# A change to a kernel

A Trainium2 kernel in raw Bass. Each change is traced through the code before it is run; then its result is given, and at the end why.

## The inputs

From the reference program:

~~~python
kernel_name = 'mk_decoder_preln_d1_seqx_r8_20c5a9'
~~~

The reference program's inputs, by name, type and shape:

~~~text
x: float32 [8, 128, 128]
ctx_1024: float32 [8, 128, 128]
L0_attn_Wq: float32 [128, 128]
L0_attn_Wk: float32 [128, 128]
L0_attn_Wv: float32 [128, 128]
L0_attn_Wo: float32 [128, 128]
L0_attn_log_c: float32 []
L0_attn_log_beta: float32 []
L0_xattn_igate_kernel: float32 [384, 4]
L0_xattn_igate_bias: float32 [4]
L0_xattn_fgate_kernel: float32 [384, 4]
L0_xattn_fgate_bias: float32 [4]
L0_xattn_outnorm_scale: float32 [128]
L0_ffn_router_w: float32 [8, 128]
L0_ffn_gate_w: float32 [8, 128, 256]
L0_ffn_gate_b: float32 [8, 256]
L0_ffn_up_w: float32 [8, 128, 256]
L0_ffn_up_b: float32 [8, 256]
L0_ffn_down_w: float32 [8, 256, 128]
L0_ffn_down_b: float32 [8, 128]
~~~

## The kernel

This version passes the check below. Parts that the changes do not touch are left out, as marked.

~~~python
import numpy as np
import concourse.bass as bass
from concourse import mybir
from contextlib import ExitStack
B, S, D = 8, 128, 128
NT = B * S
H, DH = 16, 8
XH, XD = 4, 32
E, F, FC = 8, 256, 2
CB = 4
NCH = B // CB
CT = CB * S
PB = 2
NP = B // PB
PT_ = PB * S
ACT_AT = {(13, 1): [("front", 0, 0)], (14, 2): [("front", 0, 2)], (14, 6): [("front", 0, 3)], (16, 2): [("rows", 0)],
          (17, 5): [("rows", 1), ("rows", 2), ("rows", 3)], (17, 6): [("front", 0, 4)],
          (20, 4): [("back", 0, 0), ("back", 0, 1), ("front", 1, 0), ("back", 0, 2), ("front", 1, 2)],
          (20, 5): [("front", 1, 3), ("back", 0, 6), ("front", 1, 4), ("rows", 4)],
          (21, 1): [("back", 0, 7), ("rows", 5), ("back", 0, 8), ("rows", 6), ("rows", 7)],
          (24, 2): [("back", 1, 0)], (29, 1): [("back", 1, 6)], (30, 1): [("back", 1, 7)], (31, 2): [("back", 1, 8)]}
DVE_AT = {(8, 3): [("stat", 0)], (12, 1): [("stat", 1)], (12, 4): [("stat", 2)], (13, 3): [("stat", 3)],
# ... lines 23 to 33 left out
PE_AT = {(13, 5): [("front", 0, 1)], (14, 1): [("front", 0, 2)], (14, 5): [("front", 0, 3)],
# ... lines 35 to 41 left out
POOL_BLOCKS = 2
WAIT_BIAS = 10
HALF = S // 2
NU = 2 * B
M0 = NU + 6
WS = 3
LOWS = 2 * NCH
UW = 768
SLOTS = 8
LN_EPS, ATT_EPS, HEAD_EPS = 1e-5, 1e-8, 1e-6
FAR = 1e30
C_ID = 0
C_BLK = 128
C_CM = 256
C_NSEL = 320
C_COL = C_NSEL
(K_ONE, K_C, K_G1, K_G2, K_M3, K_M36, K_EPS, K_SEPS, K_R8, K_HALF, K_1, K_HEPS, K_EPSB) = range(13)
C_IOTA = C_COL + 16
C_TOT = C_IOTA + CB * E
B_ID = 0
B_SEL = 128
B_SEL2 = B_SEL + 8
B_MASK = B_SEL2 + 2 * S
B_SLOT = B_MASK + S
B_HEAD = B_SLOT + 2
B_NSEL = B_HEAD + XH
B_TOT = B_NSEL + CB
LN_SHIFT = float(np.exp(2 * (0.693 - 0.25)))
def constants():
# ... lines 71 to 90 left out
    c[:, C_IOTA:] = np.tile(np.arange(E), CB)[None, :]
# ... lines 92 to 108 left out
def head_rows():
    p = np.arange(128)
    return (8 * (p // 32 % 2) + 2 * (p % 4) + p // 64) * DH + p // 4 % DH
def stack_rows():
    r = np.zeros((128, 4, PT_), np.float32)
    row = np.arange(128)
    r[(row // DH % SLOTS == 6) & (row % DH >= 3) & (row % DH < 6)] = 1.0
    return r.astype(mybir.dt.np(mybir.dt.bfloat16))
def decoder_layer(nc, x, ctx, ctx_t, wq_t, wk_t, wv_t, wo_t, log_c, log_beta, gates_k, gates_b,
# ... lines 118 to 121 left out
    ALU, ACT, AX = mybir.AluOpType, mybir.ActivationFunctionType, mybir.AxisListType
    es = ExitStack()
    with es:
        def sb(name, shape, dt=fp32):
            return es.enter_context(nc.sbuf_tensor(name, shape, dt))
        def over(old, shape, dt=fp32, at=0):
            n = int(np.prod(shape[1:]))
            axes = " ".join("abcd"[:len(shape) - 1])
            flat = old[0:shape[0], at:at + n]
            flat = flat if dt == fp32 else flat.bitcast(dt)
            return flat.rearrange(f"p ({axes}) -> p {axes}", **dict(zip("abcd", shape[1:])))
        def sem(name):
            return es.enter_context(nc.semaphore(name))
        q_dram = nc.dram_tensor("q_split", [NP, SLOTS, 2, 2, DH, 4, PT_], bf16, kind="Internal").ap()
        k_dram = nc.dram_tensor("k_split", [NP, SLOTS, 2, 2, DH, 4, PT_], bf16, kind="Internal").ap()
        n_dram = nc.dram_tensor("n_split", [NP, 2, 2, DH, 4, PT_], bf16, kind="Internal").ap()
# ... lines 138 to 141 left out
        headblk = cf[:, C_BLK:C_BLK + 128]
# ... lines 143 to 174 left out
        qk_sq = over(proj_mem, [128, 2, CT], at=2 * CT)
        wn = over(proj_mem, [128, 2, CT], at=4 * CT)
        r1 = over(proj_mem, [128, 2, CT], at=6 * CT)
# ... lines 178 to 181 left out
        split_mem = sb("split_mem", [128, NCH * SLOTS * CT])
        split = [split_mem[:, n * SLOTS * CT:(n + 1) * SLOTS * CT].bitcast(bf16)
                 .rearrange("p (s n t) -> p s n t", s=2, n=SLOTS) for n in range(NCH)]
# ... lines 185 to 187 left out
        sk_, sn_ = ([sb(f"{n}{k}", [128, 4, PT_], bf16) for k in range(2)] for n in ("stk", "stn"))
        sq_ = [sb(f"stq{k}", [128, 8 * PB, 2, HALF], bf16) for k in range(2)]
# ... lines 190 to 242 left out
        P1 = es.enter_context(nc.psum_tensor("P1", [128, 2, 512], fp32))
        P2 = es.enter_context(nc.psum_tensor("P2", [128, 2, 512], fp32))
        P3 = es.enter_context(nc.psum_tensor("P3", [128, 2, 512], fp32))
        PO = es.enter_context(nc.psum_tensor("PO", [128, 512], fp32))
        PM = es.enter_context(nc.psum_tensor("PM", [128, 512], fp32))
        names = ("cf_in par_in cb_in wqkv_in misc_in ctx_in exp_in stack0 out_done qsplit_done "
                 "q0_stored k0_stored n0_stored mv0_done mv1_done mv2_done r0_done xn_done tr_full xT_done v_full nrm_full hi_done "
                 "sq_done v_done wn_done split_b split_c split_done low_done par_a coef_done init_done chain_a "
                 "chain_d chain_p d2_full n1_full e2_done l1_done sqn_done wt_done lp_done ds_done pT_done "
                 "shift_done oT_done ge_done da_done sel_done prod_done dist_done nm_done o_copied o_done "
                 "x1_done gt_done causal_done nmT_full t_full pv_done oT_full wo_full g_full pre_done l1p_done "
                 "lf_done cs_full aT_done ar_full rm_done rx_done rt_full em_done enm_done ex_full dT_done cT_done hs_done hq_done hr_done lg_full "
                 "lg_done re_done rexp_done wts_done wT_full wT_done bias_full acc_done xhl_done w_ready "
# ... lines 256 to 258 left out
        sm = {n: sem(n) for n in names}
        x_in = [sem(f"x_in{c}") for c in range(NCH)]
        stored = [sem(f"stored{p}") for p in range(NP)]
        stack_in = [sem(f"stack_in{k}") for k in range(2)]
        block = es.enter_context(nc.Block())
        class At:
            def __init__(self, i, k):
                self.i, self.k = i, k
            def __add__(self, d):
                return At(self.i, self.k + d)
            def __sub__(self, d):
                return At(self.i, self.k - d)
            def there(self):
                return self.i is not None or 0 <= self.k < NU
            def n(self, more=0):
                v = self.k + more
                if self.i is None:
                    return v if v > 0 else None
                assert v > 0, "a wait on a register stays above zero"
                return self.i * 4 + v
            def batch(self, more=0):
                v = 2 * (self.k // 4) + (self.k % 2) + more
                if self.i is None:
                    return v
                assert v > 0, "a wait on a register stays above zero"
                return self.i * 2 + v
            def ends_batch(self):
                return self.k % 4 >= 2 and self.there()
        def wait(eng, name, n):
            if n is None or (isinstance(n, int) and n <= 0):
                return
            eng.wait_ge(sm[name], n)
        def pass_waits(eng):
            eng.sem_inc(sm["passed"], 1)
        def steps(step, first, last):
            for s in range(first, last + 1):
                step(At(None, s))
        def linker(eng, name):
            count = [0]
            def link(ins):
                count[0] += 1
                ins.then_inc(sm[name], 1)
                eng.wait_ge(sm[name], count[0])
            return link
        NO = {(k, c): 2 * k + c for k in range(3) for c in range(NCH)}
        MV = ("mv0_done", "mv1_done", "mv2_done")
        def chunk(t, c):
            return t[:, c * CB:(c + 1) * CB, :]
        def tok(t, c, b=None):
            return t[:, c * CT:(c + 1) * CT] if b is None else t[:, c * CT + b * S:c * CT + (b + 1) * S]
        def wide(t, *shape):
            return t.broadcast_to(list(shape))
        def load_stack(sp, bp, k, first=False):
            n = bass.ds(bp, 1)
            half = [slice(j * HALF, (j + 1) * HALF) for j in range(2)]
            if first:
                sp.wait_ge(sm["q0_stored"], 48)
            for j in range(2):
                q = q_dram[n, :, j, k].rearrange("a s d g (m t) -> (a s) d (g m) t", t=HALF)
                sp.dma_start(sq_[k][half[j], :, j, :], q).then_inc(stack_in[k], 16)
            if first:
                sp.wait_ge(sm["k0_stored"], 32)
            for j in range(2):
                sp.dma_start(sk_[k][half[j], :, :], k_dram[n, :, j, k].rearrange("a s d g t -> (a s) d (g t)")).then_inc(stack_in[k], 16)
            if first:
                sp.wait_ge(sm["n0_stored"], 16)
            for j in range(2):
                last = slice(j * HALF + HALF - DH, (j + 1) * HALF)
                sp.dma_start(sn_[k][last, :, :], n_dram[n, j, k].rearrange("a d g t -> (a d) (g t)")).then_inc(stack_in[k], 16)
        def front_banks(c):
            return (P1[:, 0, :], P1[:, 1, :]) if c == 0 else (P3[:, 0, :], P3[:, 1, :])
        def rows_bank(c):
            return PM[:, :] if c == 0 else P3[:, 0, :]
        def exp_bank(m):
            return P1[:, m % 2, :] if m < CB else P3[:, 0, :]
        def qk_bank(m):
            return P2[:, 0, :] if m < CB else PM[:, :]
        def cross_bank(m):
            return P2[:, 1, :] if m < CB else P3[:, 1, :]
        def back_banks(c):
            return (P1[:, 0, :], P1[:, 1, :]) if c == 0 else (P3[:, 0, :], P3[:, 1, :])
        def router_banks(c):
            return (PO[:, :], PO[:, :]) if c == 0 else (P3[:, 0, :], P3[:, 1, :])
        def y_bank(z, b):
            if z < 2 * E - 1:
                return PO[:, b * D:(b + 1) * D]
            return (PM[:, 0:D], P3[:, 0, 0:D], P3[:, 1, 0:D], PO[:, 0:D])[b]
        @block.sync
        def _(sp):
# ... lines 348 to 357 left out
            for k in range(2):
                sp.dma_start(sn_[k][:, :, :], stack_init).then_inc(sm["stack0"], 16)
            sp.dma_start(wo_sb[:, :], wo_t).then_inc(sm["misc_in"], 16)
            sp.dma_start(rw[:, :], router_t).then_inc(sm["misc_in"], 16)
            sp.dma_start(db[:, :], down_b).then_inc(sm["misc_in"], 16)
            sp.dma_start(gub[:, 0, :], gate_b).then_inc(sm["misc_in"], 16)
            sp.dma_start(gub[:, 1, :], up_b).then_inc(sm["misc_in"], 16)
            sp.dma_start(gb[:, :], gates_b.to_broadcast([128, 2 * XH])).then_inc(sm["misc_in"], 16)
            sp.dma_start(scale_row[:, :], norm_scale.to_broadcast([128, D])).then_inc(sm["misc_in"], 16)
            sp.dma_start(wg_raw[:, :, :], gates_k).then_inc(sm["misc_in"], 16)
            sp.dma_start(tri[:, :], const_t).then_inc(sm["misc_in"], 16)
            sp.wait_ge(sm["stack0"], 32)
            def store_slots(to, n, half, slots, done):
                cols = slice(n % 2 * PT_, (n % 2 + 1) * PT_)
                sp.dma_start(to[n, slots].rearrange("s j k d g t -> (j k d g) s t"),
                             split[n // 2][:, half, slots, cols]).then_inc(done, 16)
            def store_norms(n, done):
                cols = slice(n % 2 * PT_, (n % 2 + 1) * PT_)
                sp.dma_start(n_dram[n].rearrange("j k d g t -> (j k d g) t"), nsl[:, n // 2, cols]).then_inc(done, 16)
            def store_all(n):
                sp.wait_ge(sm["low_done"], n // 2 * 2 + 2)
                sp.wait_ge(sm["split_done"], n // 2 + 1)
                store_slots(q_dram, n, 0, slice(0, SLOTS), stored[n])
                store_slots(k_dram, n, 1, slice(0, SLOTS), stored[n])
                store_norms(n, stored[n])
            def next_stack(bp, k):
                sp.wait_ge(sm["d2_full"], bp * 4 + (2 * k - 2))
                sp.wait_ge(sm["n1_full"], bp * 4 + (2 * k - 2))
                load_stack(sp, bp, k)
            sp.wait_ge(sm["low_done"], 1)
            store_slots(q_dram, 0, 0, slice(7, 8), sm["q0_stored"])
            store_slots(q_dram, 0, 0, slice(0, 6), sm["q0_stored"])
            sp.wait_ge(sm["low_done"], 2)
            store_slots(k_dram, 0, 1, slice(0, 7), sm["k0_stored"])
            sp.wait_ge(sm["qsplit_done"], 1)
            store_slots(q_dram, 0, 0, slice(6, 7), sm["q0_stored"])
            sp.wait_ge(sm["split_done"], 1)
            store_slots(k_dram, 0, 1, slice(7, 8), sm["k0_stored"])
            store_norms(0, sm["n0_stored"])
            sp.wait_ge(sm["zeroed"], 1)
            for k in range(2):
                load_stack(sp, 0, k, first=True)
            store_all(1)
            sp.wait_ge(stored[1], 48)
            next_stack(1, 0)
            for n in range(2, NP):
                store_all(n)
            next_stack(1, 1)
# ... lines 406 to 426 left out
        def _(pool):
# ... lines 428 to 438 left out
            pool.memset(ctx1[:, :, :, XD], 1.0).then_inc(sm["init_done"], 1)
            pool.wait_ge(sm["cb_in"], 16)
            for c in range(NCH):
                pool.tensor_copy(split[c][:, 0, 7, :], cb[:, B_SLOT:B_SLOT + 1].to_broadcast([128, CT]))
                pool.tensor_copy(split[c][:, 1, 6, :], cb[:, B_SLOT + 1:B_SLOT + 2].to_broadcast([128, CT]))
            for c in range(NCH):
                for s in range(2):
                    pool.wait_ge(sm["hi_done"], 2 * c + s + 1)
                    others = split[c][:, 0, 1:3, :] if s == 0 else split[c][:, 1, 3:6:2, :]
                    pool.tensor_copy(others, split[c][:, s, s, :].unsqueeze(1).broadcast_to([128, 2, CT]))
                for s in range(2):
                    pool.wait_ge(sm["split_c"], 2 * c + s + 1)
                    first_mid, low = ((3, 5), (2, 0))[s]
                    pool.tensor_tensor(split[c][:, s, low, :], r1[:, s, :], split[c][:, s, first_mid, :],
                                       ALU.subtract).then_inc(sm["low_done"], 1)
            pool.wait_ge(sm["cf_in"], 16)
            def step(s):
# ... lines 456 to 473 left out
            def blocks(c):
                pool.wait_ge(sm["xblk_zero"], 16 * (c + 1))
                pool.wait_ge(sm["xT_done"], NO[1, c] + 1)
                for h in range(XH):
                    r = slice(h * XD, (h + 1) * XD)
                    link(pool.tensor_copy(xblk[c][r, :, h, :], tok(xT, c)[r, :].rearrange("p (b s) -> p b s", b=CB)))
                pool.sem_inc(sm["blk_done"], 1)
# ... lines 481 to 488 left out
            def prepare(z):
                w = wgu[:, z % E, :, :].rearrange("p g f -> p (g f)")
                hi = whi[z % WS][:, :, :].rearrange("p g f -> p (g f)")
                lo = wlo[z % WS][:, :, :].rearrange("p g f -> p (g f)")
                if z >= WS:
                    pool.wait_ge(sm["gu_full"], 2 * (z - WS) + 2)
                pool.tensor_copy(hi, w).then_inc(sm["whi_done"], 1)
                pool.wait_ge(sm["whi_done"], z + 1)
                pass_waits(pool)
                pool.tensor_tensor(lo, w, hi, ALU.subtract).then_inc(sm["w_ready"], 1)
            def add(z):
                pool.wait_ge(sm["y_done"], z + 1)
                if z == 0:
                    pool.wait_ge(sm["acc_done"], 1)
                wait(pool, "added", z)
                pool.tensor_tensor(chunk(acc, 0), chunk(acc, 0), yw[:, :, :], ALU.add).then_inc(sm["added"], 1)
# ... lines 505 to 511 left out
        def _(act):
            link = linker(act, "chain_a")
            A = act.activation
            act.preload_act_table_set("natural_log_exp_and_others")
            def parameters():
                act.wait_ge(sm["cf_in"], 16)
                act.wait_ge(sm["par_in"], 32)
                link(A(par_w[:, 0, :], par[:, :], ACT.Abs))
                link(A(par_w[:, 1, :], par_w[:, 0, :], ACT.Exp, scale=-1.0))
                A(par_w[:, 2, :], par_w[:, 1, :], ACT.Ln, bias=col(K_1)).then_inc(sm["par_ln"], 1)
            def rstd_start(n, var, eps, done, before, store):
                act.wait_ge(sm[before], n)
                link(A(store[0], var, ACT.Ln, bias=eps))
                A(store[1], store[0], ACT.Exp, scale=-0.5).then_inc(sm[done], 1)
            def norm_rstd(k, c):
                n = NO[k, c]
                wait(act, "xn_done", CB * (n - 1))
                rstd_start(CB * (c + 1), mv[:, n % 2, :, 1], eps_col[:, :], "r0_done", MV[k],
                           (rs[:, n % 2, 0, :], rs[:, n % 2, 1, :]))
            def evacuate_xT(n, src, dst):
                act.wait_ge(sm["tr_full"], n + 1)
                A(dst, src, ACT.Copy).then_inc(sm["xT_done"], 1)
            act.wait_ge(sm["init_done"], 1)
            norm_rstd(0, 0)
# ... lines 536 to 538 left out
            for c in range(NCH):
                wait(act, "nrm_full", 2 * c)
                for s in range(2):
                    act.wait_ge(sm["qk_full"], 2 * c + s + 1)
                    sign = 1.0 if s == 0 else -2.0
                    A(split[c][:, s, s, :], P1[:, s, :], ACT.Copy, scale=sign).then_inc(sm["hi_done"], 1)
                    A(qk_sq[:, s, :], P1[:, s, :], ACT.Square).then_inc(sm["sq_done"], 1)
                if c == 0:
                    evacuate_xT(NO[0, 1], PM[:, :], tok(xT, 1))
                act.wait_ge(sm["coef_done"], 1)
                wait(act, "split_done", c)
                for s in range(2):
                    act.wait_ge(sm["nrm_full"], 2 * c + s + 1)
                    bias = {} if s == 0 else {"bias": col(K_C)}
                    A(wn[:, s, :], P2[:, s, :], ACT.Identity, scale=coef[:, :], **bias).then_inc(sm["wn_done"], 1)
                act.wait_ge(sm["v_full"], c + 1)
                act.wait_ge(sm["init_done"], 2)
                for k in range(2):
                    va = vab[:, c * CB:(c + 1) * CB, k, 0:72].rearrange("p b (h n) -> p b h n", n=DH + 1)
                    A(va[:, :, :, 0:DH], P3[:, 0, :].rearrange("p (b k h n) -> p b k h n", b=CB, k=2, h=8)[:, :, k, :, :],
                      ACT.Copy)
                    for i in range(2):
# ... lines 561 to 567 left out
            def at(s, place):
                stages = dict(front=front, rows=rows, back=back)
                for stage, *which in ACT_AT.get((s, place), ()):
                    stages[stage](*which)
            def step(s):
# ... lines 573 to 576 left out
                def row(t, w=None):
                    r = t[:, :] if w is None else t[:, w, :]
                    return r.rearrange("p (i n) -> p i n", i=2)
# ... lines 580 to 589 left out
                if t.there():
                    wait(act, "t_full", t.n(1))
                    wait(act, "pv_done", t.n(-1))
                    if t.k == 0:
                        act.wait_ge(sm["low_done"], LOWS)
                        act.wait_ge(sm["split_done"], LOWS // 2)
                    A(row(pT, t.k % 2), P3[:, :, 0:384], ACT.Exp, scale=nbeta[:, :]).then_inc(sm["pT_done"], 1)
                x = s - 5
                if x.ends_batch():
                    act.wait_ge(sm["oT_full"], x.batch(1))
                    A(oT[:, :], PM[:, 0:128], ACT.Copy).then_inc(sm["oT_done"], 1)
                at(k_, 2)
                if u.there():
# ... lines 603 to 617 left out
                if t.there():
                    wait(act, "nmT_full", t.n(1))
                    wait(act, "t_full", t.n())
                    A(shift[0:24, :], PM[0:24, 0:64].bitcast(bf16), ACT.Copy).then_inc(sm["shift_done"], 1)
                at(k_, 6)
                if s.there():
# ... lines 624 to 627 left out
            def front(c, k):
# ... lines 629 to 632 left out
                if k == 2:
                    act.wait_ge(sm["tr_full"], n + 1)
                    A(tok(xT, c), rows_bank(c), ACT.Copy).then_inc(sm["xT_done"], 1)
                if k == 3:
                    act.wait_ge(sm["pre_done"], c + 1)
# ... lines 638 to 643 left out
            def rows(m):
                act.wait_ge(sm["ex_full"], m + 1)
                wait(act, "cT_done", m - 1)
                for h in range(XH):
                    at_ = m % CB * XH + h
                    last = A(dT[:, m % 2, h, :], exp_bank(m)[:, h * S:(h + 1) * S], ACT.Exp,
                             bias=aT[:, m // CB, at_:at_ + 1])
                last.then_inc(sm["dT_done"], 1)
            def back(c, k):
# ... lines 653 to 660 left out
                if k == 6:
                    evacuate_xT(n, back_banks(c)[0], tok(x3T, c))
                    act.wait_ge(sm["xT_done"], n + 1)
                    A(tok(xhi, c), tok(x3T, c), ACT.Copy).then_inc(sm["xhi_done"], 1)
                if k == 7:
# ... lines 666 to 671 left out
            def silu(z):
                for f in range(FC):
                    one = z % E * FC + f
                    act.wait_ge(sm["gu_full"], z * 2 + f + 1)
                    wait(act, "h_done", z * 2 + f - 1)
                    A(sil[:, f, :], (P1, P2)[f][:, 0, :], ACT.Silu, bias=gub[:, 0, one:one + 1]).then_inc(sm["sil_done"], 1)
            def scaled(z):
                act.wait_ge(sm["y_full"], z + 1)
                act.wait_ge(sm["wts_done"], 1)
                wait(act, "added", z)
                for b in range(CB):
                    last = A(yw[:, b, :], PO[:, b * D:(b + 1) * D], ACT.Copy, scale=wts[:, b, z:z + 1])
                last.then_inc(sm["y_done"], 1)
# ... lines 685 to 693 left out
        def _(dve):
            link = linker(dve, "chain_d")
            V = dve
            V.memset(sq_[0][:, :, :, :], 0.0)
            V.memset(sq_[1][:, :, :, :], 0.0).then_inc(sm["zeroed"], 1)
            def parameters():
                dve.wait_ge(sm["par_in"], 32)
                dve.wait_ge(sm["cf_in"], 16)
                link(V.tensor_scalar(par_w[:, 3, :], par[:, :], 0.0, None, ALU.max))
                dve.wait_ge(sm["par_ln"], 1)
                link(V.tensor_tensor(par_w[:, 3, :], par_w[:, 3, :], par_w[:, 2, :], ALU.add))
                V.tensor_scalar(nbeta[:, :], par_w[:, 3, 1:2], 0.5, -0.25, ALU.add, ALU.mult)
                V.scalar_tensor_tensor(coef[:, :], par_w[:, 3, 0:1], col(K_C), col(K_ONE), ALU.mult,
                                       ALU.add).then_inc(sm["coef_done"], 1)
            def refine(var, eps, r0, t, r):
                link(V.tensor_tensor(t, r0, r0, ALU.mult))
                link(V.scalar_tensor_tensor(t, var, eps, t, ALU.add, ALU.mult))
                link(V.tensor_scalar(t, t, -0.5, 1.5, ALU.mult, ALU.add))
                link(V.tensor_tensor(r, r0, t, ALU.mult))
            def inverse_root(var, eps, t, half, r):
                i32 = mybir.dt.int32
                link(V.tensor_scalar(t, var, eps, None, ALU.add))
                V.tensor_scalar(half, var, eps, -0.5, ALU.add, ALU.mult)
                link(V.tensor_scalar(r.bitcast(i32), t.bitcast(i32), 1, None, ALU.logical_shift_right))
                link(V.tensor_scalar(r.bitcast(i32), r.bitcast(i32), -1, 0x5F3759DF, ALU.mult, ALU.add))
                for _ in range(3):
                    link(V.tensor_tensor(t, r, r, ALU.mult))
                    link(V.tensor_tensor(t, t, half, ALU.mult))
                    link(V.scalar_tensor_tensor(r, t, 1.5, r, ALU.add, ALU.mult))
            def norm_stats(k, src, c):
                p = NO[k, c] % 2
                for b in range(CB):
                    last = V.bn_stats(bst[:, p, b, :], src[:, c * CB + b, :])
                link(last)
                for b in range(CB):
                    V.bn_aggr(mv[:, p, b, :], bst[:, p, b, :]).then_inc(sm[MV[k]], 1)
            def norm_rows(n, src, c):
                p = n % 2
                if n != NO[2, 1]:
                    dve.wait_ge(sm["r0_done"], n + 1)
                    refine(mv[:, p, :, 1], LN_EPS, rs[:, p, 1, :], rs[:, p, 2, :], rs[:, p, 4, :])
                wait(dve, "tr_full", n)
                for b in range(CB):
                    V.tensor_scalar(xn[:, b, :], src[:, c * CB + b, :], mv[:, p, b, 0:1], rs[:, p, 4, b:b + 1],
                                    ALU.subtract, ALU.mult).then_inc(sm["xn_done"], 1)
            for c in range(NCH):
                dve.wait_ge(x_in[c], 16)
# ... lines 741 to 744 left out
            dve.wait_ge(sm["misc_in"], 144)
            V.tensor_tensor(wg[:, :], wg_raw[:, 1, :], wg_raw[:, 2, :], ALU.add).then_inc(sm["wg_done"], 1)
            for c in range(NCH):
                for s in range(2):
                    sp_ = split[c][:, s]
                    first = sp_[:, s, :]
                    mid = sp_[:, 3:5, :] if s == 0 else sp_[:, 2:5:2, :]
                    dve.wait_ge(sm["sq_done"], 2 * c + s + 1)
                    wait(dve, "low_done", 2 * c)
                    V.scalar_tensor_tensor(r1[:, s, :], P1[:, s, :], (1.0, -2.0)[s], first, ALU.mult,
                                           ALU.subtract).then_inc(sm["split_b"], 1)
                    dve.wait_ge(sm["split_b"], 2 * c + s + 1)
                    V.tensor_copy(mid, r1[:, s, :].unsqueeze(1).broadcast_to([128, 2, CT])).then_inc(sm["split_c"], 1)
                for s in range(2):
                    dve.wait_ge(sm["wn_done"], 2 * c + s + 1)
                    link(V.scalar_tensor_tensor(w1[:, s, :], wn_top[:, s, :], col(K_G1), wn[:, s, :], ALU.mult, ALU.add))
                    link(V.scalar_tensor_tensor(w2[:, s, :], w1_top[:, s, :], col(K_G2), w1[:, s, :], ALU.mult, ALU.add))
                    if s == 0:
                        V.tensor_copy(split[c][:, 0, 6, :], w2_top[:, 0, :]).then_inc(sm["qsplit_done"], 1)
                V.tensor_scalar(split[c][:, 1, 7, :], w2_top[:, 1, :], col(K_M3), None, ALU.mult)
                V.tensor_scalar(nsl[:, c, :], w2_top[:, 1, :], col(K_M36), None, ALU.mult).then_inc(sm["split_done"], 1)
            def at(s, place):
                stages = dict(front=front, rows=rows, outs=outs, back=back, stat=stat)
                for stage, *which in DVE_AT.get((s, place), ()):
                    stages[stage](*which)
            def step(s):
                k_ = s.k
                def row(t, w):
                    return t[:, w, :].rearrange("p (i n) -> p i n", i=2)
# ... lines 774 to 799 left out
                if low.there():
# ... lines 801 to 806 left out
                    V.tensor_reduce(m[:, :, 2:4], d[:, :, 256:384].rearrange("p i (j n) -> p i j n", j=2), AX.X, ALU.min,
                                    negate=True).then_inc(sm["nm0_done"], 1)
                at(k_, 3)
                if s.there():
# ... lines 811 to 814 left out
                if t.ends_batch():
                    dve.wait_ge(sm["o_rec_done"], t.batch(1))
                    V.tensor_tensor(o_n[:, bl, :, :], o_sb[:, :, 0:DH],
                                    o_rec[:, :].unsqueeze(2).broadcast_to([128, H, DH]), ALU.mult).then_inc(sm["o_done"], 1)
                at(k_, 4)
                if low.there():
# ... lines 821 to 847 left out
            def stat(b):
                p = NO[1, b // CB] % 2
                dve.wait_ge(sm["x1_done"], b + 1)
                link(V.bn_stats(bst[:, p, b % CB, :], x1[:, b, :]))
                V.bn_aggr(mv[:, p, b % CB, :], bst[:, p, b % CB, :]).then_inc(sm["mv1_done"], 1)
            def front(c, k):
                n = NO[1, c]
                f = [gf[:, c, i, :].rearrange("p (b h) -> p b h", b=CB) for i in range(4)]
                G = front_banks(c)[1]
                if k == 1:
                    norm_rows(n, x1, c)
                if k == 3:
                    dve.wait_ge(sm["g_full"], c + 1)
                    V.tensor_tensor(gpre[:, c, :, :], G[:, 0:32].rearrange("p (b h) -> p b h", b=CB),
                                    gb[:, :].unsqueeze(1).broadcast_to([128, CB, 2 * XH]), ALU.add).then_inc(sm["pre_done"], 1)
                    dve.wait_ge(sm["pre_done"], c + 1)
                    link(V.tensor_scalar(f[1], gpre[:, c, :, XH:], 0.0, None, ALU.min))
# ... lines 865 to 871 left out
                if k == 5:
                    dve.wait_ge(sm["ar_full"], c + 1)
                    R = front_banks(c)[0][0:CB * XH, 0:S]
# ... lines 875 to 882 left out
                    V.tensor_tensor(rblk[:, :, :], tops[:, c, :].unsqueeze(1).broadcast_to(full),
                                    cb[0:80, B_HEAD:B_HEAD + XH].unsqueeze(2).broadcast_to(full), ALU.mult).then_inc(sm["rx_done"], 1)
                if k == 6:
                    dve.wait_ge(sm["rt_full"], c + 1)
                    V.tensor_tensor(gf[:, c, 3, :], G[:, 64:80], gf[:, c, 1, :], ALU.add).then_inc(sm["em_done"], 1)
            def rows(m):
                dve.wait_ge(sm["qk2_full"], m + 1)
                dve.wait_ge(sm["dT_done"], m + 1)
                wait(dve, "hh_full", m - 1)
                V.scalar_tensor_tensor(cT[:, m % 2].rearrange("p h s -> p (h s)"), qk_bank(m), XD ** -0.5,
                                       dT[:, m % 2].rearrange("p h s -> p (h s)"), ALU.mult,
                                       ALU.mult).then_inc(sm["cT_done"], 1)
            def outs(m):
                dve.wait_ge(sm["hh_full"], m + 1)
                V.tensor_copy(hs[:, m % CB, :, :],
                              cross_bank(m)[:, 0:132].rearrange("p (h n) -> p h n", h=XH)).then_inc(sm["hs_done"], 1)
            def back(c, k):
# ... lines 900 to 902 left out
                if k == 0:
                    dve.wait_ge(sm["hs_done"], CB * (c + 1))
                    link(V.tensor_reduce(hst[:, 0, :], hall[:, :, 0:XD], AX.X, ALU.add))
                    link(V.tensor_scalar(hst[:, 1, :], hst[:, 0, :], 1.0 / XD, None, ALU.mult))
                    V.tensor_tensor(hc[:, :, :], hall[:, :, 0:XD], hst[:, 1, :].unsqueeze(2).broadcast_to(full), ALU.subtract).then_inc(sm["hc_done"], 1)
                    dve.wait_ge(sm["enm_done"], c + 1)
                    link(V.scalar_tensor_tensor(hden[:, 0, :], hall[:, :, XD], -1.0, enm[:, c, :], ALU.mult, ALU.max))
# ... lines 910 to 931 left out
                if k == 4:
                    dve.wait_ge(sm["mv2_done"], CB * (c + 1))
                    inverse_root(mv[:, n % 2, :, 1], LN_EPS, rs[:, n % 2, 2, :], rs[:, n % 2, 0, :], rs[:, n % 2, 4, :])
                if k == 5:
# ... lines 936 to 939 left out
                if k == 7:
# ... lines 941 to 961 left out
                    link(V.reciprocal(rsum[:, 3, :], rsum[:, 2, :]))
                    V.tensor_tensor(chunk(wts, c), rt[:, 4, :, :], rsum[:, 3, :].unsqueeze(2).broadcast_to(all_), ALU.mult).then_inc(sm["wts_done"], 1)
                if k == 9:
                    dve.wait_ge(sm["bias_full"], c + 1)
# ... lines 966 to 969 left out
            def hidden(z):
                for f in range(FC):
                    one = z % E * FC + f
                    dve.wait_ge(sm["sil_done"], z * 2 + f + 1)
                    wait(dve, "y_full", z - 1)
                    V.scalar_tensor_tensor(hT[:, z % 2 * 2 + f, :], (P1, P2)[f][:, 1, :], gub[:, 1, one:one + 1],
                                           sil[:, f, :], ALU.add, ALU.mult).then_inc(sm["h_done"], 1)
            def weigh(z):
# ... lines 978 to 981 left out
                wait(dve, "y_done", z)
                wait(dve, "acc_done", 2 if z > WAIT_BIAS else 0)
                for b in range(CB):
                    t = c * CB + b
# ... lines 986 to 1003 left out
        def _(pe):
            def mm(out_, lhsT, rhs, start=True, stop=True, **more):
                return nc.tensor.matmul(out_, lhsT, rhs, start=start, stop=stop, **more)
            def transpose_rows(n, P):
                pe.wait_ge(sm["xn_done"], CB * (n + 1))
                for b in range(CB):
                    last = mm(P[:, b * S:(b + 1) * S], xn[:, b, :], ident, is_transpose=True)
                last.then_inc(sm["tr_full"], 1)
            pe.wait_ge(sm["cf_in"], 16)
            pe.wait_ge(sm["wqkv_in"], 48)
            others = wv_sb[:, :].rearrange("p (m q n) -> p m q n", m=4, q=2)[:, :, 1, :]
            for c in range(NCH):
                if c == 0:
                    transpose_rows(NO[0, 0], PM)
                pe.wait_ge(sm["xT_done"], NO[0, c] + 1)
                for s, w in enumerate((wq_sb, wk_sb)):
                    wait(pe, "split_b", 2 * c)
                    mm(P1[:, s, :], w[:, :], tok(xT, c)).then_inc(sm["qk_full"], 1)
                if c == 0:
                    transpose_rows(NO[0, 1], PM)
                wait(pe, "v_done", c)
                for b in range(CB):
                    mm(P3[:, 0, b * S:(b + 1) * S], tok(xT, c, b), wv_sb[:, :])
                for b in range(CB):
                    last = mm(P3[HALF:128, 1, b * 64:(b + 1) * 64], tok(xT, c, b)[:, 0:HALF], others)
                last.then_inc(sm["v_full"], 1)
                wait(pe, "wn_done", 2 * c)
                for s in range(2):
                    pe.wait_ge(sm["sq_done"], 2 * c + s + 1)
                    mm(P2[:, s, :], headblk, qk_sq[:, s, :]).then_inc(sm["nrm_full"], 1)
            def scores(u, P, right, done):
                k, bl = u.k % 4 // 2, u.k % 2
                keys = bl * S
                for g in range(4):
                    i, j = g // 2, g % 2
                    q = [sq_[k][:, (g * PB + bl) * 2 + m].rearrange("p h t -> p (h t)") for m in range(2)]
                    mm(P[:, i, j * S:(j + 1) * S], q[1], right[k][:, g, keys:keys + S])
                    last = mm(P[:, i, 2 * S + j * HALF:2 * S + (j + 1) * HALF], q[0], right[k][:, g, keys:keys + HALF])
                last.then_inc(sm[done], 1)
            def pair_count(u, each):
                m = (u.k // 4 + 1) * each
                return m if u.i is None else u.i * each + m
            def at(s, place):
                stages = dict(front=front, ex=ex, qk=qk, outs=outs, back=back)
                for stage, *which in PE_AT.get((s, place), ()):
                    stages[stage](*which)
            def step(s):
                k_ = s.k
                u = s + 1
                if u.there():
                    wait(pe, "sel_done", u.n())
                    wait(pe, "wn_done", 4)
                    wait(pe, "split_b", 4)
                    k = u.k % 4 // 2
                    pe.wait_ge(stack_in[k], pair_count(u, 96))
                    pass_waits(pe)
                    scores(u, P2, sn_, "n1_full")
                at(k_, 1)
                u = s + 2
                if u.there():
                    wait(pe, "e2_done", u.n())
                    wait(pe, "split_b", 4)
                    k = u.k % 4 // 2
                    pe.wait_ge(stack_in[k], pair_count(u, 96))
                    pass_waits(pe)
                    scores(u, P1, sk_, "d2_full")
                t = s - 5
                if t.ends_batch():
                    pe.wait_ge(sm["oT_done"], t.batch(1))
                    mm(PM[:, 0:128], oT[:, :], wo_sb[:, :]).then_inc(sm["wo_full"], 1)
                at(k_, 2)
                t = s - 3
# ... lines 1076 to 1110 left out
                if t.there():
                    wait(pe, "nm_done", t.n(1))
                    wait(pe, "shift_done", t.n())
                    if s.k == 14:
                        pe.wait_ge(sm["xT_done"], NO[1, 0] + 1)
                    x_ = s - 5
                    if x_.ends_batch():
                        wait(pe, "x1_done", x_.batch(1))
                    mm(PM[0:24, 0:64].bitcast(bf16), nm_top[:, t.k % 2, :], ident_b,
                       is_transpose=True).then_inc(sm["nmT_full"], 1)
                at(k_, 4)
                t = s - 2
# ... lines 1123 to 1137 left out
                if t.ends_batch():
# ... lines 1139 to 1142 left out
                    if t.k % 4 == 3:
                        pe.wait_ge(sm["x1_done"], t.batch())
                    mm(PM[:, 0:128], o_n[:, t.k % 2, :, :].rearrange("p h n -> p (h n)"), ident, is_transpose=True).then_inc(sm["oT_full"], 1)
                at(k_, 6)
            pe.wait_ge(sm["init_done"], 2)
# ... lines 1148 to 1150 left out
            def front(c, k):
                Z, G = front_banks(c)
# ... lines 1153 to 1156 left out
                if k == 2:
                    pe.wait_ge(sm["ctx_in"], 32)
                    pe.wait_ge(sm["xT_done"], NO[1, c] + 1)
                    pe.wait_ge(sm["e2_done"] if c == 0 else sm["pT_done"], NU)
                    for b in range(CB):
                        cols = slice(b * 2 * XH, (b + 1) * 2 * XH)
# ... lines 1163 to 1168 left out
                if k == 4:
                    pe.wait_ge(sm["aT_done"], c + 1)
                    mm(Z[0:CB * XH, 0:S], aT[:, c, :], ident, is_transpose=True).then_inc(sm["ar_full"], 1)
                if k == 5:
                    pe.wait_ge(sm["rm_done"], c + 1)
# ... lines 1174 to 1189 left out
            def qk(m):
                c, b = m // CB, m % CB
                if b == 0:
                    pe.wait_ge(sm["blk_done"], c + 1)
                    if c == 0:
                        pe.wait_ge(sm["sel_done"], NU)
                    else:
                        pe.wait_ge(sm["x1_done"], B)
                wait(pe, "cT_done", m)
                mm(qk_bank(m), tok(ctxT, c, b), xblk[c][:, b].rearrange("p h s -> p (h s)")).then_inc(sm["qk2_full"], 1)
            def outs(m):
                if m == 0:
                    pe.wait_ge(sm["par_a"], 1)
                if m == CB:
                    pe.wait_ge(sm["em_done"], 2)
                pe.wait_ge(sm["cT_done"], m + 1)
                wait(pe, "hs_done", m)
                for h in range(XH):
                    last = mm(cross_bank(m)[:, h * 33:(h + 1) * 33], cT[:, m % 2, h, :], ctx1[:, m, h, :])
                last.then_inc(sm["hh_full"], 1)
            def back(c, k):
                T, U = back_banks(c)
                W, V = router_banks(c)
# ... lines 1213 to 1233 left out
            def gate_up(z):
# ... lines 1235 to 1243 left out
                for f in range(FC):
                    wait(pe, "h_done", z * 2 + f - 1)
                    P = (P1, P2)[f]
# ... lines 1247 to 1279 left out
def kernel(**inputs):
# ... lines 1281 to 1304 left out
    args = [nc.dram_tensor(n, v.shape, mybir.dt.from_np(v.dtype), kind="ExternalInput").ap() for n, v in arrays.items()]
    out = nc.dram_tensor("out", (B, S, D), mybir.dt.float32, kind="ExternalOutput").ap()
# ... lines 1307 to 1310 left out
~~~

## The check

Each version is built for the chip and then run in the instruction-level simulator with its race detector on. The run must end, and the outputs must be finite and agree with the reference within bounds. A version can fail by a data race, a semaphore race, a deadlock, NaN or inf, wrong values, a read of memory that it has not written, or a refusal by the build. The simulator fills memory that was never written with NaN and refuses most reads of bytes that still belong to an earlier tile. The race detector takes semaphore waits and drains, with what follows from them, as order. Queue order serves between TensorE's matmuls and transposes, except in the row-tile case below; on another engine it does not order a compute instruction's write after an earlier compute instruction's read, whatever the distance. It also counts as data races, when nothing orders them, two engines on one PSUM bank and 32-partition quadrant, reads included; two matmuls from different row tiles of one tiling mode into one bank and quadrant; and two Pool instructions in which different Q7 cores both read or both write the same 16 partitions, the cores being counted from each operand's start partition. A wait on an engine's compute instruction covers its earlier compute instructions. Most reads of SBUF or PSUM bytes last written under another tensor's name are refused, padding included.

## Change 1, to the kernel above

~~~diff
--- before.py
+++ after.py
@@ -246,7 +246,7 @@
         PO = es.enter_context(nc.psum_tensor("PO", [128, 512], fp32))
         PM = es.enter_context(nc.psum_tensor("PM", [128, 512], fp32))
         names = ("cf_in par_in cb_in wqkv_in misc_in ctx_in exp_in stack0 out_done qsplit_done "
-                 "q0_stored k0_stored n0_stored mv0_done mv1_done mv2_done r0_done xn_done tr_full xT_done v_full nrm_full hi_done "
+                 "q0_stored k0_stored n0_stored mv0_done mv1_done mv2_done r0_done xn_done tr_full xT_done v_full nrm_full hi_done repeated "
                  "sq_done v_done wn_done split_b split_c split_done low_done par_a coef_done init_done chain_a "
                  "chain_d chain_p d2_full n1_full e2_done l1_done sqn_done wt_done lp_done ds_done pT_done "
                  "shift_done oT_done ge_done da_done sel_done prod_done dist_done nm_done o_copied o_done "
@@ -308,23 +308,20 @@
             return t[:, c * CT:(c + 1) * CT] if b is None else t[:, c * CT + b * S:c * CT + (b + 1) * S]
         def wide(t, *shape):
             return t.broadcast_to(list(shape))
-        def load_stack(sp, bp, k, first=False):
-            n = bass.ds(bp, 1)
-            half = [slice(j * HALF, (j + 1) * HALF) for j in range(2)]
-            if first:
-                sp.wait_ge(sm["q0_stored"], 48)
+        half = [slice(j * HALF, (j + 1) * HALF) for j in range(2)]
+        def load_queries(dma, bp, k):
             for j in range(2):
-                q = q_dram[n, :, j, k].rearrange("a s d g (m t) -> (a s) d (g m) t", t=HALF)
-                sp.dma_start(sq_[k][half[j], :, j, :], q).then_inc(stack_in[k], 16)
-            if first:
-                sp.wait_ge(sm["k0_stored"], 32)
+                q = q_dram[bass.ds(bp, 1), :, j, k].rearrange("a s d g (m t) -> (a s) d (g m) t", t=HALF)
+                dma.dma_start(sq_[k][half[j], :, j, :], q).then_inc(stack_in[k], 16)
+        def load_keys(dma, bp, k):
             for j in range(2):
-                sp.dma_start(sk_[k][half[j], :, :], k_dram[n, :, j, k].rearrange("a s d g t -> (a s) d (g t)")).then_inc(stack_in[k], 16)
-            if first:
-                sp.wait_ge(sm["n0_stored"], 16)
+                keys = k_dram[bass.ds(bp, 1), :, j, k].rearrange("a s d g t -> (a s) d (g t)")
+                dma.dma_start(sk_[k][half[j], :, :], keys).then_inc(stack_in[k], 16)
+        def load_norms(dma, bp, k):
             for j in range(2):
                 last = slice(j * HALF + HALF - DH, (j + 1) * HALF)
-                sp.dma_start(sn_[k][last, :, :], n_dram[n, j, k].rearrange("a d g t -> (a d) (g t)")).then_inc(stack_in[k], 16)
+                norms = n_dram[bass.ds(bp, 1), j, k].rearrange("a d g t -> (a d) (g t)")
+                dma.dma_start(sn_[k][last, :, :], norms).then_inc(stack_in[k], 16)
         def front_banks(c):
             return (P1[:, 0, :], P1[:, 1, :]) if c == 0 else (P3[:, 0, :], P3[:, 1, :])
         def rows_bank(c):
@@ -367,6 +364,19 @@
             sp.dma_start(wg_raw[:, :, :], gates_k).then_inc(sm["misc_in"], 16)
             sp.dma_start(tri[:, :], const_t).then_inc(sm["misc_in"], 16)
             sp.wait_ge(sm["stack0"], 32)
+            def repeat(c, half, slots, of):
+                many = len(range(SLOTS)[slots])
+                sp.dma_start(split[c][:, half, slots, :],
+                             split[c][:, half, of, :].unsqueeze(1).broadcast_to([128, many, CT])).then_inc(sm["repeated"], 16)
+            def repeat_parts(c):
+                sp.wait_ge(sm["hi_done"], 2 * c + 1)
+                repeat(c, 0, slice(1, 3), 0)
+                sp.wait_ge(sm["hi_done"], 2 * c + 2)
+                repeat(c, 1, slice(3, 6, 2), 1)
+                sp.wait_ge(sm["split_c"], 2 * c + 1)
+                repeat(c, 0, slice(4, 5), 3)
+                sp.wait_ge(sm["split_c"], 2 * c + 2)
+                repeat(c, 1, slice(4, 5), 2)
             def store_slots(to, n, half, slots, done):
                 cols = slice(n % 2 * PT_, (n % 2 + 1) * PT_)
                 sp.dma_start(to[n, slots].rearrange("s j k d g t -> (j k d g) s t"),
@@ -376,6 +386,7 @@
                 sp.dma_start(n_dram[n].rearrange("j k d g t -> (j k d g) t"), nsl[:, n // 2, cols]).then_inc(done, 16)
             def store_all(n):
                 sp.wait_ge(sm["low_done"], n // 2 * 2 + 2)
+                sp.wait_ge(sm["repeated"], 64 * (n // 2 + 1))
                 sp.wait_ge(sm["split_done"], n // 2 + 1)
                 store_slots(q_dram, n, 0, slice(0, SLOTS), stored[n])
                 store_slots(k_dram, n, 1, slice(0, SLOTS), stored[n])
@@ -383,11 +394,14 @@
             def next_stack(bp, k):
                 sp.wait_ge(sm["d2_full"], bp * 4 + (2 * k - 2))
                 sp.wait_ge(sm["n1_full"], bp * 4 + (2 * k - 2))
-                load_stack(sp, bp, k)
-            sp.wait_ge(sm["low_done"], 1)
+                load_queries(sp, bp, k)
+                load_keys(sp, bp, k)
+                load_norms(sp, bp, k)
+            repeat_parts(0)
             store_slots(q_dram, 0, 0, slice(7, 8), sm["q0_stored"])
+            sp.wait_ge(sm["low_done"], 2)
+            sp.wait_ge(sm["repeated"], 64)
             store_slots(q_dram, 0, 0, slice(0, 6), sm["q0_stored"])
-            sp.wait_ge(sm["low_done"], 2)
             store_slots(k_dram, 0, 1, slice(0, 7), sm["k0_stored"])
             sp.wait_ge(sm["qsplit_done"], 1)
             store_slots(q_dram, 0, 0, slice(6, 7), sm["q0_stored"])
@@ -395,8 +409,14 @@
             store_slots(k_dram, 0, 1, slice(7, 8), sm["k0_stored"])
             store_norms(0, sm["n0_stored"])
             sp.wait_ge(sm["zeroed"], 1)
-            for k in range(2):
-                load_stack(sp, 0, k, first=True)
+            sp.wait_ge(sm["q0_stored"], 48)
+            load_queries(sp, 0, 0)
+            load_queries(sp, 0, 1)
+            sp.wait_ge(sm["k0_stored"], 32)
+            load_keys(sp, 0, 1)
+            sp.wait_ge(sm["n0_stored"], 16)
+            load_norms(sp, 0, 1)
+            repeat_parts(1)
             store_all(1)
             sp.wait_ge(stored[1], 48)
             next_stack(1, 0)
@@ -442,10 +462,6 @@
                 pool.tensor_copy(split[c][:, 0, 7, :], cb[:, B_SLOT:B_SLOT + 1].to_broadcast([128, CT]))
                 pool.tensor_copy(split[c][:, 1, 6, :], cb[:, B_SLOT + 1:B_SLOT + 2].to_broadcast([128, CT]))
             for c in range(NCH):
-                for s in range(2):
-                    pool.wait_ge(sm["hi_done"], 2 * c + s + 1)
-                    others = split[c][:, 0, 1:3, :] if s == 0 else split[c][:, 1, 3:6:2, :]
-                    pool.tensor_copy(others, split[c][:, s, s, :].unsqueeze(1).broadcast_to([128, 2, CT]))
                 for s in range(2):
                     pool.wait_ge(sm["split_c"], 2 * c + s + 1)
                     first_mid, low = ((3, 5), (2, 0))[s]
@@ -551,6 +567,12 @@
                     act.wait_ge(sm["nrm_full"], 2 * c + s + 1)
                     bias = {} if s == 0 else {"bias": col(K_C)}
                     A(wn[:, s, :], P2[:, s, :], ACT.Identity, scale=coef[:, :], **bias).then_inc(sm["wn_done"], 1)
+                if c == 1:
+                    act.wait_ge(sm["stack0"], 32)
+                    act.wait_ge(sm["k0_stored"], 32)
+                    load_keys(act, 0, 0)
+                    act.wait_ge(sm["n0_stored"], 16)
+                    load_norms(act, 0, 0)
                 act.wait_ge(sm["v_full"], c + 1)
                 act.wait_ge(sm["init_done"], 2)
                 for k in range(2):
@@ -748,13 +770,13 @@
                 for s in range(2):
                     sp_ = split[c][:, s]
                     first = sp_[:, s, :]
-                    mid = sp_[:, 3:5, :] if s == 0 else sp_[:, 2:5:2, :]
+                    mid = sp_[:, 3 - s, :]
                     dve.wait_ge(sm["sq_done"], 2 * c + s + 1)
                     wait(dve, "low_done", 2 * c)
                     V.scalar_tensor_tensor(r1[:, s, :], P1[:, s, :], (1.0, -2.0)[s], first, ALU.mult,
                                            ALU.subtract).then_inc(sm["split_b"], 1)
                     dve.wait_ge(sm["split_b"], 2 * c + s + 1)
-                    V.tensor_copy(mid, r1[:, s, :].unsqueeze(1).broadcast_to([128, 2, CT])).then_inc(sm["split_c"], 1)
+                    V.tensor_copy(mid, r1[:, s, :]).then_inc(sm["split_c"], 1)
                 for s in range(2):
                     dve.wait_ge(sm["wn_done"], 2 * c + s + 1)
                     link(V.scalar_tensor_tensor(w1[:, s, :], wn_top[:, s, :], col(K_G1), wn[:, s, :], ALU.mult, ALU.add))
@@ -1019,18 +1041,18 @@
                 for s, w in enumerate((wq_sb, wk_sb)):
                     wait(pe, "split_b", 2 * c)
                     mm(P1[:, s, :], w[:, :], tok(xT, c)).then_inc(sm["qk_full"], 1)
-                if c == 0:
-                    transpose_rows(NO[0, 1], PM)
+                wait(pe, "wn_done", 2 * c)
+                for s in range(2):
+                    pe.wait_ge(sm["sq_done"], 2 * c + s + 1)
+                    mm(P2[:, s, :], headblk, qk_sq[:, s, :]).then_inc(sm["nrm_full"], 1)
+                    if c == 0 and s == 0:
+                        transpose_rows(NO[0, 1], PM)
                 wait(pe, "v_done", c)
                 for b in range(CB):
                     mm(P3[:, 0, b * S:(b + 1) * S], tok(xT, c, b), wv_sb[:, :])
                 for b in range(CB):
                     last = mm(P3[HALF:128, 1, b * 64:(b + 1) * 64], tok(xT, c, b)[:, 0:HALF], others)
                 last.then_inc(sm["v_full"], 1)
-                wait(pe, "wn_done", 2 * c)
-                for s in range(2):
-                    pe.wait_ge(sm["sq_done"], 2 * c + s + 1)
-                    mm(P2[:, s, :], headblk, qk_sq[:, s, :]).then_inc(sm["nrm_full"], 1)
             def scores(u, P, right, done):
                 k, bl = u.k % 4 // 2, u.k % 2
                 keys = bl * S
~~~

### Trace

1. The diff, hunk by hunk.
- Names: adds semaphore `repeated`.
- `load_stack` becomes `load_queries`, `load_keys` and `load_norms`. They write `sq_`, `sk_` and `sn_` and increment `stack_in[k]`. `half` moves to the outer scope.
- SP gains `repeat` and `repeat_parts`: DMAs inside `split[c]`, +16 on `repeated`.
- `store_all` waits `repeated` at 64 or 128.
- SP prologue: the wait on `low_done` 1 is removed, `repeat_parts(0)` stands in its place, and `low_done` 2 and `repeated` 64 come after the store of q slot 7.
- SP first loads: queries for k = 0 and 1, keys and norms for k = 1 only, then `repeat_parts(1)`.
- Pool: the copies of the high parts are removed, with their `hi_done` waits.
- ACT, c == 1: issues `load_keys(act, 0, 0)` and `load_norms(act, 0, 0)`.
- DVE: `mid` shrinks to one slot, `3 - s`.
- PE: the norm matmuls into P2 move before the v matmuls, and the transpose into PM goes between them.

2. Slots of `split`. Queries (half 0): ACT writes 0, SP repeats into 1 and 2 (`slice(1, 3)`, of 0), DVE writes 3, SP repeats into 4, Pool writes low 5, DVE writes 6, Pool writes the constant 7. Keys (half 1): ACT writes 1, SP repeats into 3 and 5 (`slice(3, 6, 2)`), DVE writes 2, SP repeats into 4, Pool writes low 0, Pool writes the constant 6, DVE writes 7. All sixteen are covered. The old layout had mids at 3, 4 and at 2, 4, which is the same.

3. Shapes of the repeat. `len(range(8)[slice(3, 6, 2)])` is 2, so destination and source are both [128, 2, 512] in bf16. The source repeats with step 0 in a middle dimension; the DMA page of the Trainium skill lets a source repeat, and the destination names each element once. Source and destination slots differ, and dim 0 is the partition dimension on both sides. The DMA is legal.

4. Sources of the repeat. `hi_done` 1 follows ACT's write of q slot 0, and 2 follows k slot 1. `split_c` 1 follows DVE's write of q slot 3, and 2 follows k slot 2. For c = 1 the waits are 3, 4, 3, 4. Each source is ordered by a wait.

5. Could `repeated` be met by mixed increments? Chunk 0 issues four DMAs, 64 in all, and SP waits 64 before it comes to `repeat_parts(1)`. Then 128 needs all eight. `store_all(1)` asks for 64, already held. No mixture can satisfy a wait early.

6. Now the removed wait. The old order was `sp.wait_ge(sm["low_done"], 1)` and then `store_slots(q_dram, 0, 0, slice(7, 8), sm["q0_stored"])`. That store reads `split[0][:, 0, 7, 0:PT_]`. The writer is Pool: `pool.tensor_copy(split[c][:, 0, 7, :], cb[:, B_SLOT:B_SLOT + 1]...)`, with no `then_inc`. Pool's next printed increment is `low_done`, on the first `tensor_tensor` subtract. A wait on that covers Pool's earlier copies, so `low_done` 1 was the order for slot 7. What orders it now?

7. Before the store SP waits on `stack0` 32 (SP's own DMAs), `hi_done` 1 and 2 and `split_c` 1 and 2. Each is followed back.
- `hi_done` comes from ACT after `qk_full` from PE, and before that `init_done` 1. The printed `init_done` increment on Pool, `pool.memset(ctx1...)`, stands before the `cb_in` wait and the slot copies. A wait it satisfies cannot cover later copies.
- `split_c` comes from DVE after `sq_done` and `split_b`. Its only Pool wait is `wait(dve, "low_done", 2 * c)`, which for c = 0 is 0 and so is dropped by `wait`.
- PE for c = 0 waits `xT_done`, `cf_in`, `wqkv_in` and `xn_done`, none signalled by Pool's copies.
- Lines 348 to 357, 536 to 538 and 741 to 744 are left out. But the four copies carry no increment, and between them and the first `low_done` no Pool increment is printed, so an unseen wait could reach them only through `low_done` or a later Pool signal, and `low_done` 1 itself comes after `split_c` 1.

8. Could `low_done` 1 be forced before `split_c` 2 by some other road? DVE goes from s = 0 to s = 1 with the waits `sq_done` 2 and `split_b` 2 only; `r1[:, 1, :]` is another half. So `split_c` 2 can arrive while Pool is still at its constants. The wait on `low_done` 2 now stands one line after the store. The DMA read of q slot 7 is therefore unordered with Pool's write: a RAW with no edge.

9. How would it show? Pool waits only on its early memsets and `cb_in` and then makes four copies of 512 elements a partition. SP gets to the store only after loads, a layer norm, transposes, projections and splitting. In time the copy very probably has landed, so the bytes read would be right and not NaN. The detector counts waits and not time, so the pair is reported.

10. The rest, briefly. k slot 6, also a Pool constant, is stored after `low_done` 2, which covers it. q slots 0 to 5 are stored after `low_done` 2 and `repeated` 64. q slot 6 waits `qsplit_done`. Those hold.

11. `stack_in[0]` now counts 32 from SP and 64 from ACT's queue; PE waits for 96, the full sum. The next loads of stack 0 wait `d2_full` 2 and `n1_full` 2, which follow PE's wait at 96. The count stays clean.

12. ACT's loads: `stack0` 32 orders `sn_[0]` after its initial load, and `k0_stored` and `n0_stored` order the DRAM reads. Does ACT block SP in turn? SP's path to `n0_stored` needs `low_done` 2, `split_done` 1 and chunk 0 of ACT, all before ACT's c == 1 wait. There is no cycle.

13. PE reorder: `sq_done` 1 comes from ACT before `evacuate_xT` waits `tr_full` 2. PE's transpose follows the s = 0 norm matmul, and ACT waits `nrm_full` only after evacuating. P2 for c = 1 waits `wn_done` 2. This ends without a cycle or a bank conflict.

14. Weighing: the lost `low_done` 1 before the slot 7 store is a missing order on every schedule, and it is met at SP's first store. Nothing else printed fails earlier. The forecast is a data race on `split[0][:, 0, 7, :]` between Pool's `tensor_copy` and SP's DMA read; a read of unwritten bytes is the less likely form.

Verdict before the run: it fails with a data race (chance of passing: 4 in 100).

### Result

The version failed with a data race.

~~~text
RaceCondition: Single-core race (core 0)
READ(split_mem) without proper synchronization with prior op WRITE(split_mem) which is Pool instruction #16, but this READ is only synchronized with Pool instructions through #5. The current op is SDMA packets on HWDGE queue of SP (qSPDynamicHW) engines 0,1,2,3,4,5,6,7,8,9,10,11,12,13,14,15 (#24 on engine 0).
Prior Instruction I-220 :  PL TensorCopy wait:S[cb_in]>=16 out=[dt.bfloat16@split_mem_set+3584:[[16384, 128], [1, 512]]] in=[dt.bfloat16@cb_set+520:[[530, 128], [0, 512]]] 
Current Instruction I-81 :  SP DMACopy out=[dt.bfloat16@q_split_set+229376:[[256, 128], [1, 256]]] in=[dt.bfloat16@split_mem_set+3584:[[16384, 128], [1, 256]]] queue=qSPDynamicHW mode=Copy oob_is_err=True cce_op=AluOpType.bypass single_packet=False ant_dge_precooked=True  update:S[q0_stored]+=16
~~~

## Trying a fix

Steps 6 and 7 found it. I-220 is Pool #16, the uncounted constant copy into q slot 7; I-81 is SP's slot 7 store, ordered only through Pool #5. The store needs the removed wait on `low_done` 1, which follows both constant copies of chunk 0. Other stores wait `low_done` 2 or 4.

~~~diff
--- before.py
+++ after.py
@@ -399,4 +399,5 @@
                 load_norms(sp, bp, k)
             repeat_parts(0)
+            sp.wait_ge(sm["low_done"], 1)
             store_slots(q_dram, 0, 0, slice(7, 8), sm["q0_stored"])
             sp.wait_ge(sm["low_done"], 2)
~~~

`low_done` 1 is signalled by Pool's first subtract, after every constant copy, so the slot 7 read gains its edge. That subtract needs `split_c` 1 and no DMA from SP, so no cycle arises, and no count changes. The repeats, ACT's loads and the PE order stay. The remaining risk is a fault hidden behind this early one, in left-out lines or in the split of `stack_in[0]` over two queues; the printed waits cover both. Chance of passing: 88 in 100.

The patched version passed the check.

The pass confirms that the restored wait closes the race; the patched version was not run on a chip. It is a cure. It holds the slot 7 store until Pool's first subtract, so an overlap that the change opened is given up. The store does not need that very wait, as the try says: any wait that reaches the slot 7 copy, such as one on a signal of the copy itself, would give the edge. The forecast's "no DMA from SP" is false: before `split_c` 1, DVE waits `misc_in` 144, fed by SP loads. Those are issued earlier, so no cycle follows. "The printed waits cover both" cannot speak for left-out lines.

## Why change 1 failed

The rule is the check's: only waits and drains, with what follows from them, order two engines, and a wait on an engine's compute instruction covers its earlier compute instructions. Before the change, the wait on the first low part also covered the unsignalled constant copies in front of it.

On a chip, the Trainium skill's architecture page says engines synchronise only through semaphores, so the store could send stale bytes of slot 7. In practice Pool has likely finished long before, but nothing guarantees it.

The trace in hindsight. The forecast was right, by the real cause. Steps 6 and 7 decided it, and they hold. Step 7 had to argue around lines left out; the message's count of Pool instructions closes that doubt. Step 9 guessed at timing: its expectation that the pair would be reported is borne out, while whether the copy would have landed in time on a chip was not tested. Steps 10 to 13 named no second fault, and the patched version passes with the `repeated` waits, the ACT loads and the PE order kept.

To carry over. When a wait is removed or moved, list every earlier read and write which it also covered, here Pool's constant copies, and for each that conflicts with a later access, find another order that reaches it before that access.
